# A change to a kernel

A Trainium2 kernel in raw Bass. Each change is traced through the code before it is run; then its result is given, and at the end why.

## The inputs

From the reference program:

~~~python
kernel_name = 'mk_adaln_d1_jaxref_r8_f18e88'
~~~

The reference program's inputs, by name, type and shape:

~~~text
L0_attn_hidden_states: float32 [8, 512, 128]
L0_attn_Wq: float32 [128, 128]
L0_attn_Wk: float32 [128, 128]
L0_attn_Wv: float32 [128, 128]
L0_attn_Wb: float32 [4, 128]
L0_attn_qconv_w: float32 [128, 4]
L0_attn_kconv_w: float32 [128, 4]
L0_attn_vconv_w: float32 [128, 4]
L0_attn_fir_short_w: float32 [4, 32, 3]
L0_attn_fir_long_w: float32 [4, 32, 63]
L0_attn_gate_w1: float32 [256, 160]
L0_attn_gate_b1: float32 [256]
L0_attn_gate_w2: float32 [16, 256]
L0_attn_log_temp: float32 [4]
L0_attn_base_bias: float32 [4, 4]
L0_attn_floor_raw: float32 [4, 4]
L0_attn_onorm_w: float32 [32]
L0_attn_Wo: float32 [128, 128]
L0_ffn_router_prob: float32 [4, 256, 4]
L0_ffn_norm_w: float32 [128]
L0_ffn_norm_b: float32 [128]
L0_ffn_q_w: float32 [128, 128]
L0_ffn_q_b: float32 [128]
L0_ffn_k_w: float32 [128, 128]
L0_ffn_k_b: float32 [128]
L0_ffn_v_w: float32 [128, 128]
L0_ffn_v_b: float32 [128]
L0_ffn_o_w: float32 [128, 128]
L0_ffn_o_b: float32 [128]
L0_c: float32 [8, 128]
L0_wmod: float32 [128, 768]
~~~

## The kernel

This version passes the check below. Parts that the changes do not touch are left out, as marked.

~~~python
from contextlib import ExitStack
import numpy as np
import concourse.bass as bass
from concourse import mybir
F32 = mybir.dt.float32
BF16 = mybir.dt.bfloat16
ALU = mybir.AluOpType
ACT = mybir.ActivationFunctionType
AX = mybir.AxisListType.X
P = 128
B, T, D = 8, 512, 128
NT = B * T // P
# ... lines 13 to 27 left out
        self.engine, self.sem, self.n = engine, sem, 0
    def link(self, ins):
        self.n += 1
        ins.then_inc(self.sem, 1)
        self.engine.wait_ge(self.sem, self.n)
# ... lines 33 to 37 left out
def build(nc, a, out, stop=99):
    with ExitStack() as ctx:
# ... lines 40 to 60 left out
        chain_act, chain_dve, chain_pool = sem("chain_act"), sem("chain_dve"), sem("chain_pool")
        order = {}
        def chain(engine, s):
            if s not in order:
                order[s] = [0]
            count = order[s]
            def link(ins):
                count[0] += 1
                ins.then_inc(s, 1)
                engine.wait_ge(s, count[0])
            return link
# ... lines 72 to 89 left out
        with nc.Block() as block:
# ... lines 91 to 101 left out
            def _(act):
# ... lines 103 to 111 left out
                act.preload_act_table_set("natural_log_exp_and_others")
                for g in range(4):
                    act.wait_ge(s_stats, g + 1)
                    link = chain(act, chain_act)
# ... lines 116 to 124 left out
            def _(dve):
                link = chain(dve, chain_dve)
# ... lines 127 to 161 left out
        with nc.Block() as block:
# ... lines 163 to 208 left out
            def _(dve):
                link = chain(dve, chain_dve)
# ... lines 211 to 254 left out
        with nc.Block() as block:
# ... lines 256 to 281 left out
            def _(act):
                act.preload_act_table_set("natural_log_exp_and_others")
# ... lines 284 to 344 left out
        def invert(engine, s, h0, h1):
            link = chain(engine, s)
# ... lines 347 to 357 left out
        with nc.Block() as block:
# ... lines 359 to 362 left out
            def _(pool):
                invert(pool, chain_pool, HD, H).then_inc(s_xp, 1)
# ... lines 365 to 556 left out
        with nc.Block() as block:
# ... lines 558 to 608 left out
            def _(dve):
                evacuate(dve, dve.tensor_copy, 1, s_cd, range(0, 8))
                link = chain(dve, chain_dve)
# ... lines 612 to 636 left out
        with nc.Block() as block:
# ... lines 638 to 645 left out
            def _(act):
                act.preload_act_table_set("natural_log_exp_and_others")
                link = chain(act, chain_act)
# ... lines 649 to 658 left out
            def _(dve):
                link = chain(dve, chain_dve)
# ... lines 661 to 697 left out
        with nc.Block() as block:
# ... lines 699 to 739 left out
            def _(dve):
                link = chain(dve, chain_dve)
# ... lines 742 to 773 left out
        kstack = [half(5 + k, 1) for k in range(3)]
# ... lines 775 to 806 left out
        with nc.Block() as block:
# ... lines 808 to 850 left out
            def _(act):
                act.preload_act_table_set("natural_log_exp_and_others")
# ... lines 853 to 860 left out
                link = chain(act, chain_act)
# ... lines 862 to 874 left out
            def _(pool):
                pool.tensor_copy(crep, bc(cT[:], 2, P)).then_inc(s_crep, 1)
                pool.wait_ge(s_pr, 1)
                for q in range(JQ):
                    link = chain(pool, chain_pool)
# ... lines 880 to 884 left out
                for k in (1, 2):
                    pool.memset(vaug[k][:, :, :, FD:FD + 1], 1.0)
                    pool.memset(vaug[k][:, :, :, FD + 1:], 0.0)
            @block.vector
            def _(dve):
                link = chain(dve, chain_dve)
                logit = slab[:, 8, 0:512].rearrange("p (n w) -> p n w", w=NP_)
                link(dve.tensor_reduce(gt[:, 0, :], logit, AX, ALU.max))
                dve.tensor_tensor(e, logit, bc(gt[:, 0, :], 2, NP_), ALU.subtract).then_inc(s_mx, 1)
                dve.wait_ge(s_ex, 1)
                link(dve.tensor_reduce(gt[:, 1, :], e, AX, ALU.add))
                link(dve.reciprocal(gt[:, 2, :], gt[:, 1, :]))
                link(dve.tensor_tensor(e, e, bc(gt[:, 2, :], 2, NP_), ALU.mult))
                link(dve.tensor_tensor(e.rearrange("p (j h) w -> p j (h w)", h=H), e.rearrange("p (j h) w -> p j (h w)", h=H),
                                       bc(fl, 1, C), ALU.max))
                link(dve.tensor_reduce(gt[:, 1, :], e, AX, ALU.add))
                link(dve.reciprocal(gt[:, 2, :], gt[:, 1, :]))
                dve.tensor_tensor(probs, e, bc(gt[:, 2, :], 2, NP_), ALU.mult).then_inc(s_pr, 1)
                dve.wait_ge(s_pr, 1)
                mixed = slab[:, 5, :]
                def normalise(q):
                    part, n = slice(1024 * q, 1024 * q + 1024), slice(32 * q, 32 * q + 32)
                    v3 = lambda t: t[:, part].rearrange("p (n d) -> p n d", d=DH)
                    dve.wait_ge(s_rr, q + 1)
                    dve.tensor_tensor(v3(mixed), v3(mixed), bc(gt[:, 6, n], 2, DH), ALU.mult).then_inc(s_mixn, 1)
                def square_sums(q):
                    part, n = slice(1024 * q, 1024 * q + 1024), slice(32 * q, 32 * q + 32)
                    dve.wait_ge(s_m1, q + 1)
                    dve.tensor_reduce(gt[:, 4, n], slab[:, 6, part].rearrange("p (n d) -> p n d", d=DH), AX, ALU.add).then_inc(s_ms, 1)
                for q in range(JQ):
                    part, n = slice(1024 * q, 1024 * q + 1024), slice(32 * q, 32 * q + 32)
                    v3 = lambda t: t[:, part].rearrange("p (n d) -> p n d", d=DH)
                    dve.tensor_tensor(v3(mixed), v3(short_c), bc(probs[:, n, 0], 2, DH), ALU.mult)
                    link(dve.tensor_tensor(v3(long_c), v3(long_c), bc(probs[:, n, 1], 2, DH), ALU.mult))
                    link(dve.tensor_tensor(mixed[:, part], mixed[:, part], long_c[:, part], ALU.add))
                    if q:
                        square_sums(q - 1)
                    dve.wait_ge(s_vp, 2 * q + 1)
                    link(dve.tensor_tensor(mixed[:, part], mixed[:, part], delta_c[:, part], ALU.add))
                    if q:
                        normalise(q - 1)
                    dve.wait_ge(s_vp, 2 * q + 2)
                    dve.tensor_tensor(mixed[:, part], mixed[:, part], v_c[:, part], ALU.add).then_inc(s_mix, 1)
                square_sums(JQ - 1)
                normalise(JQ - 1)
                dve.wait_ge(s_ga2, 1)
                for k in range(2):
                    half = slice(4 * k, 4 * k + 4)
                    o = bank[4 + k][:].rearrange("p (b n) -> p b n", b=4)
                    i = dve.tensor_copy(gab[:, half, :], o)
                link(i)
                gate_sign(dve, link, gaR, gab, gab)
                link(dve.tensor_scalar(woT, woT, onorm, None, ALU.mult))
                for b in range(B):
                    dve.tensor_tensor(gaR[:, b, :], gaR[:, b, :], woT, ALU.mult).then_inc(s_wog, 1)
                dve.wait_ge(s_me2, B)
                gate_sign(dve, link, modR[:, :, 2, :], gtmp, gtmp2)
                def aggregate(b):
                    dve.wait_ge(s_x1, b + 1)
                    for t in range(TPB * b, TPB * b + TPB):
                        i = dve.bn_aggr(mvx[:, t, :], stx[:, t, :])
                    return i
                dve.wait_ge(s_xagain, 16)
                for b in range(B):
                    dve.wait_ge(s_wp, b + 1)
                    tiles = slice(TPB * b, TPB * b + TPB)
                    link(dve.tensor_tensor(x1[:, tiles, :], x1[:, tiles, :], bank[b % 4][:].rearrange("p (t d) -> p t d", d=D),
                                           ALU.add))
                    for t in range(TPB * b, TPB * b + TPB):
                        i = dve.bn_stats(stx[:, t, :], x1[:, t, :])
                    i.then_inc(s_x1, 1)
                    if b:
                        aggregate(b - 1)
                link(aggregate(B - 1))
        if stop == 11:
            return dump(nc, sem, out, slab, [0, 5, 1, 7])
        lnx = slab[:, 10, 3136:3136 + NT]
        rx = slab[:, 10, 3168:3168 + NT]
        s_lnx, s_rx = sem("s_lnx"), sem("s_rx")
        scale = float(D) ** -0.5
# ... lines 965 to 970 stand in the diff
                pool.wait_ge(s_me2, B + 1)
            @block.scalar
            def _(act):
                act.preload_act_table_set("natural_log_exp_and_others")
                act.activation(lnx, mvx[:, :, 1], ACT.Ln, bias=eps_ln).then_inc(s_lnx, 1)
                act.wait_ge(s_lnx, 1)
                act.activation(rx, lnx, ACT.Exp, scale=-0.5).then_inc(s_rx, 1)
                act.wait_ge(s_rx, 1)
# ... lines 979 to 986 stand in the diff
        part_dram = nc.dram_tensor("qk_parts", (2, FH, FD, 3, T), BF16, kind="Internal").ap()
        m_dram = nc.dram_tensor("neg_max", (64, P), BF16, kind="Internal").ap()
        names = ("f_v1 f_r1 f_xh f_h2 f_v2 f_r2 f_xn f_tT f_xnT f_q f_qf f_k f_kf f_v f_V f_split f_spq f_spk f_stack "
                 "f_s1 f_max f_mm f_mT f_mr f_mw f_mq f_sT f_exp f_pv f_oc f_oT f_rc f_at f_aT f_attT f_op f_t1 f_y "
                 "f_out f_store f_ln f_ob f_st2 f_st3 f_rcy f_mh").split()
        s = {n: sem(n) for n in names}
        def attention(engine, stage):
            for k in (-2, -1):
                stage(k, k % 3, k + 2 < B, k + 1 >= 0, k >= 0)
            with engine.Fori(0, 2) as trip:
                for r in range(3):
                    stage(trip * 3 + r, r, True, True, True)
            for k in (6, 7):
                stage(k, k % 3, False, k + 1 < B, True)
        with nc.Block() as block:
            @block.sync
            def _(sp):
                def stage(k, r, do_a, do_m, do_b):
                    if do_a:
                        b, rb = k + 2, (r + 2) % 3
                        for n, (parts, stack, which, written) in enumerate(((qparts, qstack[rb], QP, "f_spq"),
                                                                            (kparts, kstack[rb], KP, "f_spk"))):
                            sp.wait_ge(s["f_split"], 2 * b + n + 1)
                            sp.dma_start(part_dram[n].rearrange("h d n t -> (h d) n t"), parts).then_inc(s[written], 16)
                            sp.wait_ge(s[written], 16 * b + 16)
                            for g in range(6):
                                sp.dma_start(stack[FD * g:FD * g + FD, :, :],
                                             part_dram[n, :, :, which[g], :].rearrange("h d t -> d h t")).then_inc(s["f_stack"], 16)
                    if do_m:
                        b, rb = k + 1, (r + 1) % 3
                        sp.wait_ge(s["f_mr"], b + 1)
                        sp.dma_start(m_dram, mT).then_inc(s["f_mw"], 16)
                        sp.wait_ge(s["f_mw"], 16 * b + 16)
                        sp.dma_start(qstack[rb][96:98, :, :], m_dram.rearrange("(n h t) q -> n h (t q)", n=2, h=FH)).then_inc(s["f_mq"], 16)
                    if do_b:
                        b = k
                        sp.wait_ge(s["f_out"], b + 1)
                        if isinstance(b, int):
                            dst, src = out[TPB * b:TPB * b + TPB], x1[:, TPB * b:TPB * b + TPB, :]
                        else:
                            dst, src = out[bass.ds(b * TPB, TPB)], x1[:, bass.ds(b * TPB, TPB), :]
                        sp.dma_start(dst.rearrange("t p d -> p t d"), src).then_inc(s["f_store"], 16)
                attention(sp, stage)
                sp.wait_ge(s["f_store"], 16 * B)
            @block.tensor
            def _(pe):
                misc, obank = bank[7], bank[6]
                def share(i):
                    return (30 * i) // 16, (30 * (i + 1)) // 16
                def stage(k, r, do_a, do_m, do_b):
                    a_, m_, b_ = k + 2, k + 1, k
                    ra, rm, rb = (r + 2) % 3, (r + 1) % 3, r
                    pa = {}
                    def pass1(n0, n1):
                        for n in range(n0, n1):
                            h, t = n // TPB, n % TPB
                            if n == 0:
                                pe.wait_ge(s["f_stack"], 192 * m_ + 192)
                            if not (n < 2 and isinstance(k, int) and k == -1):
                                pe.wait_ge(s["f_max"], 32 * m_ + n - 1)
                            pe.matmul(bank[n % 2][:], qstack[rm][0:96, h, P * t:P * t + P], kstack[rm][0:96, h, :],
                                      start=True, stop=True).then_inc(s["f_s1"], 1)
                    def scoresT(u, pr):
                        g, kt = u // 4, u % 4
                        n = 2 * u + pr
                        if n == 0:
                            pe.wait_ge(s["f_mq"], 16 * b_ + 16)
                        if n >= 2:
                            pe.wait_ge(s["f_exp"], 16 * b_ + n - 1)
                        for i in range(2):
                            h = 4 * g + 2 * pr + i
                            m = pe.matmul(bank[2 + 2 * pr + i][:], kstack[rb][0:98, h, P * kt:P * kt + P],
                                          qstack[rb][0:98, h, :], start=True, stop=True)
                        m.then_inc(s["f_sT"], 1)
                    def pv(u):
                        g, kt = u // 4, u % 4
                        if u == 0:
                            pe.wait_ge(s["f_V"], b_ + 1)
                        if kt == 0 and g == 1:
                            pe.wait_ge(s["f_oc"], 2 * b_ + 1)
                        pe.wait_ge(s["f_exp"], 16 * b_ + 2 * u + 2)
                        for i in range(4):
                            m = pe.matmul(obank[32 * i:32 * i + 32, :], vaug[rb][:, kt, 4 * g + i, :], pT[:, 4 * (u % 2) + i, :],
                                          start=kt == 0, stop=kt == 3)
                        m.then_inc(s["f_pv"], 1)
                    def otrans(g):
                        pe.wait_ge(s["f_oc"], 2 * b_ + g + 1)
                        for t in range(TPB):
                            m = pe.transpose(misc[:, P * t:P * t + P], oc[g][:, P * t:P * t + P], ident)
                        m.then_inc(s["f_oT"], 1)
                    def xtrans():
                        pe.wait_ge(s["f_xn"], a_ + 1)
                        for t in range(TPB):
                            m = pe.transpose(misc[:, P * t:P * t + P], xn2[:, P * t:P * t + P], ident)
                        m.then_inc(s["f_tT"], 1)
                    def proj(kind):
                        if kind == 0:
                            pe.wait_ge(s["f_xnT"], a_ + 1)
                            pe.matmul(misc[:], w2[:, 0, :], xnT[0], start=True, stop=True).then_inc(s["f_q"], 1)
                        elif kind == 1:
                            pe.wait_ge(s["f_qf"], a_ + 1)
                            pe.matmul(misc[:], w2[:, 1, :], xnT[0], start=True, stop=True).then_inc(s["f_k"], 1)
                        else:
                            pe.wait_ge(s["f_kf"], a_ + 1)
                            for t in range(TPB):
                                m = pe.matmul(misc[:, P * t:P * t + P], xnT[0][:, P * t:P * t + P], w2[:, 2, :], start=True, stop=True)
                            m.then_inc(s["f_v"], 1)
                    def atrans():
                        pe.wait_ge(s["f_at"], 2 * b_ + 2)
                        for t in range(TPB):
                            m = pe.transpose(misc[:, P * t:P * t + P], att[:, P * t:P * t + P], ident)
                        m.then_inc(s["f_aT"], 1)
                    def oproj():
                        pe.wait_ge(s["f_attT"], b_ + 1)
                        for t in range(TPB):
                            w = D >> t
                            m = pe.matmul(misc[:, P * t:P * t + w], attT[0:w, P * t:P * t + P], w2[0:w, 3, 0:w], start=True, stop=True)
                        m.then_inc(s["f_op"], 1)
                    for u in range(8):
                        for pr in range(2):
                            if do_m:
                                pass1(*share(2 * u + pr))
                            if do_b:
                                scoresT(u, pr)
                        if do_b and u:
                            pv(u - 1)
                        if do_a and u == 1:
                            xtrans()
                        if do_a and u in (2, 3, 4):
                            proj(u - 2)
                        if do_b and u == 6:
                            if do_a:
                                pe.wait_ge(s["f_V"], a_ + 1)
                            otrans(0)
                    if do_b:
                        pv(7)
                    if do_b:
                        pe.wait_ge(s["f_at"], 2 * b_ + 1)
                        otrans(1)
                    if do_m:
                        pass1(30, 32)
                    if do_b:
                        atrans()
                    if do_m:
                        pe.wait_ge(s["f_mm"], m_ + 1)
                        pe.transpose(obank[0:32, 0:64].bitcast(BF16), mm[:, 0:32], identb[:])
                        pe.transpose(obank[32:64, 0:64].bitcast(BF16), mm[:, 32:64], identb[:]).then_inc(s["f_mT"], 1)
                    if do_b:
                        oproj()
                    if do_m:
                        pe.wait_ge(s["f_mr"], m_ + 1)
                    if do_b:
                        pe.wait_ge(s["f_rcy"], b_ + 1)
                    elif do_a and do_m:
                        pe.wait_ge(s["f_V"], a_ + 1)
                attention(pe, stage)
# ... lines 1143 to 1149 stand in the diff
                    def rstd():
                        act.wait_ge(s["f_v2"], a_ + 1)
                        act.activation(rr[:, 0, :], mv3[:, :, 1], ACT.Ln, bias=eps_ln).then_inc(s["f_ln"], 1)
                        act.wait_ge(s["f_ln"], a_ + 1)
                        act.activation(rr[:, 1, :], rr[:, 0, :], ACT.Exp, scale=-0.5).then_inc(s["f_r2"], 1)
                    def exps(u):
                        for pr in range(2):
                            n = 2 * u + pr
                            act.wait_ge(s["f_sT"], 16 * b_ + n + 1)
                            if u >= 2:
                                act.wait_ge(s["f_pv"], 8 * b_ + u - 1)
                            src = wide[pr]
                            act.activation(pT[:, 4 * (u % 2) + 2 * pr:4 * (u % 2) + 2 * pr + 2, :], src, ACT.Exp).then_inc(s["f_exp"], 1)
                    def xevac():
                        act.wait_ge(s["f_tT"], a_ + 1)
                        for t in range(TPB):
                            w = D >> t
                            i = act.activation(xnT[0][0:w, P * t:P * t + P], misc[0:w, P * t:P * t + P], ACT.Identity,
                                               bias=cols[0:w, 1:2], scale=cols[0:w, 0:1])
                        i.then_inc(s["f_xnT"], 1)
                    def qkevac(kind):
                        if kind == 0:
                            act.wait_ge(s["f_q"], a_ + 1)
                            if not (static and k == -2):
                                act.wait_ge(s["f_split"], 2 * a_)
                            act.activation(qf, misc[:], ACT.Identity, bias=cols[:, 4:5], scale=scale).then_inc(s["f_qf"], 1)
                        else:
                            act.wait_ge(s["f_k"], a_ + 1)
                            act.activation(kf, misc[:], ACT.Identity, bias=cols[:, 3:4]).then_inc(s["f_kf"], 1)
                    def ocevac(g):
                        act.wait_ge(s["f_pv"], 8 * b_ + 4 * g + 4)
                        act.activation(oc[g], obank[:], ACT.Copy).then_inc(s["f_oc"], 1)
                    for u in range(8):
                        if do_b:
                            exps(u)
                            if u == 4:
                                ocevac(0)
                        if do_a and u == 0:
                            rstd()
                        if do_a and u == 1:
                            xevac()
                        if do_a and u in (2, 3):
                            qkevac(u - 2)
                    if do_b:
                        ocevac(1)
                        act.wait_ge(s["f_aT"], b_ + 1)
                        act.activation(attT, misc[:], ACT.Copy).then_inc(s["f_attT"], 1)
                    if do_m:
                        act.wait_ge(s["f_mT"], m_ + 1)
                        if not (static and k == -1):
                            act.wait_ge(s["f_mw"], 16 * m_)
                        act.activation(mT, obank[0:64, 0:64].bitcast(BF16), ACT.Copy).then_inc(s["f_mr"], 1)
                attention(act, stage)
            @block.gpsimd
            def _(pool):
                def batch(t, b, i=None):
                    if isinstance(b, int):
                        return t[:, b, i, :]
                    return t[:, bass.ds(b, 1), i, :].rearrange("p o d -> p (o d)")
                def stage(k, r, do_a, do_m, do_b):
                    a_, b_ = k + 2, k
                    static = isinstance(k, int)
                    h2 = h2buf[(r + 2) % 3]
                    link = lambda i, n: (i.then_inc(s["f_ob"], 1), pool.wait_ge(s["f_ob"], 9 * a_ + n))
                    if do_a:
                        v = lambda t: t.rearrange("p (t d) -> p t d", d=D)
                        pool.wait_ge(s["f_xh"], a_ + 1)
                        link(pool.tensor_tensor(v(xh2), v(xh2), bc(batch(modR, a_, 1), 1, TPB), ALU.mult), 1)
                        pool.tensor_tensor(v(h2), v(xh2), bc(batch(modR, a_, 0), 1, TPB), ALU.add).then_inc(s["f_h2"], 1)
                    if do_b:
                        if not do_a:
                            pool.wait_ge(s["f_y"], b_)
                        pool.tensor_tensor(t1, h2buf[r], obR, ALU.add).then_inc(s["f_t1"], 1)
                    round_ = lambda dst, src: pool.tensor_tensor(dst, src, one1.broadcast_to([P, T]), ALU.mult)
                    if do_a:
                        for n, (src, parts, ready, written) in enumerate(((qf, qparts, "f_qf", "f_spq"), (kf, kparts, "f_kf", "f_spk"))):
                            pool.wait_ge(s[ready], a_ + 1)
                            if not (static and k == -2):
                                pool.wait_ge(s[written], 16 * a_)
                            o = 1 + 4 * n
                            link(round_(parts[:, 0, :], src), o + 1)
                            link(pool.tensor_tensor(res, src, parts[:, 0, :], ALU.subtract), o + 2)
# ... lines 1232 to 1237 stand in the diff
                misc = bank[7]
                def batch(t, b):
                    if isinstance(b, int):
                        return t[:, TPB * b:TPB * b + TPB, :]
                    return t[:, bass.ds(b * TPB, TPB), :]
                def gb(b):
                    if isinstance(b, int):
                        return modR[:, b, 2, :]
                    return modR[:, bass.ds(b, 1), 2, :].rearrange("p o d -> p (o d)")
                def stage(k, r, do_a, do_m, do_b):
                    a_, m_, b_ = k + 2, k + 1, k
                    static = isinstance(k, int)
                    h2 = h2buf[(r + 2) % 3]
                    def maxima(n0, n1):
                        for n in range(n0, n1):
                            dve.wait_ge(s["f_s1"], 32 * m_ + n + 1)
                            dve.tensor_reduce(mx[:, n:n + 1], bank[n % 2][:], AX, ALU.max).then_inc(s["f_max"], 1)
                    def statistics(src, st, mv, name, tag, between):
                        for t in range(TPB):
                            i = dve.bn_stats(st[:, t, :], src(t))
                        i.then_inc(s[tag], 1)
                        dve.wait_ge(s[tag], a_ + 1)
                        between()
                        for t in range(TPB):
                            i = dve.bn_aggr(mv[:, t, :], st[:, t, :])
                        i.then_inc(s[name], 1)
                    def x1tile(t):
                        if static:
                            return x1[:, TPB * a_ + t, :]
                        return x1[:, bass.ds(a_ * TPB + t, 1), :].rearrange("p o d -> p (o d)")
                    def normed(dst, src, mean, rstd, done):
                        for t in range(TPB):
                            i = dve.tensor_scalar(dst[:, P * t:P * t + P], src(t), mean(t), rstd(t), ALU.subtract, ALU.mult)
                        i.then_inc(s[done], 1)
                    def column(x, t):
                        if static:
                            return x[:, TPB * a_ + t:TPB * a_ + t + 1]
                        return x[:, bass.ds(a_ * TPB + t, 1)]
                    def onorm_(g):
                        dve.wait_ge(s["f_oT"], 2 * b_ + g + 1)
                        o = misc[:].rearrange("p (t h d) -> p t h d", t=TPB, h=4)
                        dve.reciprocal(rc[:, g, :, :], o[:, :, :, FD]).then_inc(s["f_rc"], 1)
                        dve.wait_ge(s["f_rc"], 2 * b_ + g + 1)
                        dst = att.rearrange("p (t h d) -> p t h d", t=TPB, h=FH)[:, :, 4 * g:4 * g + 4, :]
                        for t in range(TPB):
                            i = dve.tensor_tensor(dst[:, t], o[:, t, :, 0:FD], bc(rc[:, g, t, :], 2, FD), ALU.mult)
                        i.then_inc(s["f_at"], 1)
                    def final():
                        dve.wait_ge(s["f_t1"], b_ + 1)
                        dve.wait_ge(s["f_op"], b_ + 1)
                        for t in range(TPB):
                            w = D >> t
                            i = dve.tensor_tensor(t1[:, P * t:P * t + w], t1[:, P * t:P * t + w], misc[:, P * t:P * t + w], ALU.add)
                        i.then_inc(s["f_rcy"], 1)
                        dve.wait_ge(s["f_rcy"], b_ + 1)
                        v = lambda t: t.rearrange("p (t d) -> p t d", d=D)
                        dve.tensor_tensor(v(outbuf[0]), v(t1), bc(gb(b_), 1, TPB), ALU.mult).then_inc(s["f_y"], 1)
                        dve.wait_ge(s["f_y"], b_ + 1)
                        dve.tensor_tensor(batch(x1, b_), v(outbuf[0]), batch(x1, b_), ALU.add).then_inc(s["f_out"], 1)
                    if do_a:
                        normed(xh2, x1tile, lambda t: column(mvx[:, :, 0], t), lambda t: column(rx, t), "f_xh")
                    for u in range(8):
                        if do_m:
                            maxima((30 * u) // 8 + (u == 1 and do_a), (30 * (u + 1)) // 8)
                        if do_a and u == 0:
                            dve.wait_ge(s["f_h2"], a_ + 1)
                            tile = lambda t: h2[:, P * t:P * t + P]
                            statistics(tile, st3, mv3, "f_v2", "f_st3", lambda: do_m and maxima(3, 4))
                            dve.wait_ge(s["f_r2"], a_ + 1)
                            normed(xn2, tile, lambda t: mv3[:, t, 0:1], lambda t: rr[:, 1, t:t + 1], "f_xn")
                        if do_a and u == 5:
                            dve.wait_ge(s["f_v"], a_ + 1)
                            dst = vaug[(r + 2) % 3][:, :, :, 0:FD]
                            dve.tensor_tensor(dst, misc[:].rearrange("p (t h d) -> p t h d", t=TPB, h=FH),
                                              bc(vbR.rearrange("p (h d) -> p h d", h=FH), 1, TPB), ALU.add).then_inc(s["f_V"], 1)
                        if do_b and u == 7:
                            onorm_(0)
                    if do_b:
                        onorm_(1)
                    if do_m:
                        maxima(30, 32)
                        dve.wait_ge(s["f_max"], 32 * m_ + 32)
                        if not (static and k == -1):
# ... lines 1321 to 1401 left out
~~~

## The check

Each version is built for the chip and then run in the instruction-level simulator with its race detector on. The run must end, and the outputs must be finite and agree with the reference within bounds. A version can fail by a data race, a semaphore race, a deadlock, NaN or inf, wrong values, a read of memory that it has not written, or a refusal by the build. The simulator fills memory that was never written with NaN and refuses most reads of bytes that still belong to an earlier tile.

## Change 1, to the kernel above

~~~diff
--- before.py
+++ after.py
@@ -965,6 +965,8 @@
         with nc.Block() as block:
             @block.gpsimd
             def _(pool):
+                link = chain(pool, chain_pool)
+                link(pool.memset(kstack[0][96:98, 5:, :], 1.0))
                 pool.memset(xnT[0], 0.0)
                 pool.memset(vaug[0][:, :, :, FD:FD + 1], 1.0)
                 pool.memset(vaug[0][:, :, :, FD + 1:], 0.0).then_inc(s_me2, 1)
@@ -979,8 +981,7 @@
             @block.vector
             def _(dve):
                 link = chain(dve, chain_dve)
-                for k in range(3):
-                    dve.memset(kstack[k][96:98, :, :], 1.0)
+                dve.memset(kstack[0][96:98, 0:5, :], 1.0)
                 link(dve.tensor_scalar(cols[:, 4:5], cols[:, 2:3], scale, None, ALU.mult))
         QP = (0, 0, 1, 1, 0, 2)
         KP = (0, 1, 0, 1, 2, 0)
@@ -1143,7 +1144,6 @@
             @block.scalar
             def _(act):
                 misc, obank = bank[7], bank[6]
-                act.preload_act_table_set("natural_log_exp_and_others")
                 def stage(k, r, do_a, do_m, do_b):
                     a_, m_, b_ = k + 2, k + 1, k
                     static = isinstance(k, int)
@@ -1232,6 +1232,11 @@
                             link(round_(parts[:, 1, :], res), o + 3)
                             link(pool.tensor_tensor(res, res, parts[:, 1, :], ALU.subtract), o + 4)
                             round_(parts[:, 2, :], res).then_inc(s["f_split"], 1)
+                    if static and k == -1:
+                        pool.wait_ge(s["f_split"], 2 * a_ + 2)
+                        links = chain(pool, chain_pool)
+                        for n in (1, 2):
+                            links(pool.memset(kstack[n][96:98, :, :], 1.0))
                 attention(pool, stage)
             @block.vector
             def _(dve):
~~~

### Trace

1. Hunk by hunk.
   - Setup block, pool: a chained memset of `kstack[0][96:98, 5:, :]`, using `chain_pool`.
   - Setup block, DVE: the loop over three `kstack` buffers becomes one memset of `kstack[0][96:98, 0:5, :]`.
   - Attention block, scalar: `act.preload_act_table_set` is removed.
   - Attention block, pool: at static `k == -1`, a wait on `f_split` and two chained memsets of `kstack[1]` and `kstack[2]`, rows 96:98.

2. Coverage of `kstack[0]`. The head index is the middle dimension; `h = 4 * g + 2 * pr + i` runs 0 to 7. DVE writes heads 0 to 4 and pool writes 5 to 7, so all eight are written and the byte ranges are disjoint. Both writes are in the setup block; the first reader of rows 96:98 is `scoresT` at k=0 in the next block. The old DVE memset crossed the same block boundary without a semaphore of its own, and pool additionally waits on its link. Covered.

3. Legality. Memset is a GpSimd operation on SBUF, two partitions starting at 96, owned by one Q7 core. The dtype and row range are what DVE wrote, and no PSUM is touched. Nothing here is illegal.

4. Semaphore `chain_pool`. `order` keeps one count per semaphore, so a new `chain(pool, chain_pool)` continues the old number. Each link increments once and waits for that number on the same engine. The printed earlier uses also run on pool. Could the Fori body repeat such a link with a frozen count? The guard is `static and k == -1`; the loop passes a non-int `k`, so the new code is emitted once, before the loop. Counts stay exact.

5. The new wait, `f_split >= 2 * a_ + 2` with a_=1, asks for 4. Increments: two at k=-2, two at k=-1, all issued by pool earlier in its stream. Their own waits on `f_qf`, `f_kf` and the `f_spq`/`f_spk` stores precede them as before. Value 4 is reached without anything later on pool, so this does not block.

6. Do the late memsets collide with traffic on `kstack[1]` or `kstack[2]` during k=-2 and k=-1? SP writes `stack[FD * g:FD * g + FD]` for six g. The operand sizes in `pass1` end at 96, so the DMAs fill partitions 0 to 95. `pass1` reads `[0:96]`. Only `scoresT` reads `[0:98]`, and `do_b` is false for k<0. At k=0 it reads `kstack[0]`. Could another buffer alias those two rows? Anything writing them after setup would have destroyed the ones that the passing code placed at setup. No collision follows from the printed lines.

7. Is `kstack[1]` ordered before PE reads it at k=1? Pool waits on both links, then at k=0 (a_=2) issues `f_h2` to 3. DVE waits `f_h2 >= 3`, runs `statistics`, raising `f_v2`; ACT `rstd` waits on it and raises `f_r2`; DVE waits, then `normed` raises `f_xn` to 3. PE at k=0, u=1 runs `xtrans`, waiting `f_xn >= 3`. PE reads `kstack[1]` only at k=1, later in its stream. The chain is complete, and every link is a wait on completion.

8. `kstack[2]` is first read with row 98 as its bound at k=2, one stage later, so the same chain covers it. At k=3 to 7 the rows are reused; the DMAs stop at partition 95, so the ones persist. At k=7, rb=1 still holds them.

9. Could the delay deadlock pool against the others? DVE at k=-1 waits for pool's `f_h2`, ACT and SP for `f_split`, both incremented before the memsets. The memsets themselves wait for no other engine. It costs time only.

10. The removed preload. The attention block uses Ln, Exp, Identity and Copy. The setup block's scalar program preloads `natural_log_exp_and_others` and then runs Ln and Exp; no activation in between changes it. The Trainium skill says that set holds both exp and ln, that copy and identity are fillers in every set, and that a back-end pass puts loads before activations needing them. Does a missing set enter the loop? The active set is already the right one, so neither trip meets a different table. How the builder itself tracks this is not printed.

11. Weighing: the riskiest access is PE's k=1 read of `kstack[1][96:98]`, ordered by `pe.wait_ge(s["f_xn"], a_ + 1)` at k=0. The preload removal leaves a small doubt. No fault was found, so a pass is forecast.

Verdict before the run: it passes the check (chance of passing: 85 in 100).

### Result

The version passed the check.

## Why change 1 passed

A near version failed with a data race:

~~~text
RaceCondition: Serialization hazard (Pool instruction with Q7 core 0 writing SBUF partitions 96-111 then Pool instruction with Q7 core 6 writing SBUF partitions 96-111): the earlier instruction is Pool instruction #125 and engine Pool is only synchronized with Pool instructions through #124 when the current instruction issues; two Q7 cores both reading, or both writing, the same 16 SBUF partitions at the same time can corrupt data and hang the Pool engine (seen on trn2 hardware). Make the Pool engine wait for the earlier instruction's completion before it issues the current one.
Earlier instruction:
[cut]
~~~

From that version to this one:

~~~diff
--- before.py
+++ after.py
@@ -966,5 +966,6 @@
             @block.gpsimd
             def _(pool):
-                pool.memset(kstack[0][96:98, 5:, :], 1.0)
+                link = chain(pool, chain_pool)
+                link(pool.memset(kstack[0][96:98, 5:, :], 1.0))
                 pool.memset(xnT[0], 0.0)
                 pool.memset(vaug[0][:, :, :, FD:FD + 1], 1.0)
@@ -1233,6 +1234,8 @@
                             round_(parts[:, 2, :], res).then_inc(s["f_split"], 1)
                     if static and k == -1:
+                        pool.wait_ge(s["f_split"], 2 * a_ + 2)
+                        links = chain(pool, chain_pool)
                         for n in (1, 2):
-                            pool.memset(kstack[n][96:98, :, :], 1.0)
+                            links(pool.memset(kstack[n][96:98, :, :], 1.0))
                 attention(pool, stage)
             @block.vector
~~~

The place most open to breakage is the Pool queue around the memsets that start at partition 96. In those, Q7 core 0 serves partitions 96-111. In a Pool instruction that starts at partition 0, core 6 serves them. The Trainium skill's GPSIMD page says completion does not hold back the next Pool instruction, so queue order alone does not keep two cores apart. That two cores must not write the same 16 partitions at once is the message's rule.

In setup, `link(pool.memset(kstack[0][96:98, 5:, :], 1.0))` increments `chain_pool` and waits before `pool.memset(xnT[0], 0.0)`, whose 128-partition write gives core 6 those partitions. The near version had the bare memset. Its message, core 0 writing 96-111 and then core 6, with #125 not yet waited for, likely names this pair.

At `k == -1` the danger is on both sides. `pool.wait_ge(s["f_split"], 2 * a_ + 2)` waits for 4, the last `round_` write, before core 0 starts. The `links` waits complete the two memsets before the k=0 multiply on `xh2`. The near version had neither; its run reports only one hazard, so these other pairs were not run separately.

Data also reaches its reader: `f_h2`, `f_v2`, `f_r2` and `f_xn` lead from the late memsets to PE.

On a chip. No chip run of this version is shown, and a pass in the simulator leaves that open.

The trace in hindsight. The forecast was right. One sentence of step 7 is false as written: PE does not read `kstack[1]` only at k=1, since `pass1` at k=0 (`rm` is 1) already reads its rows 0:96. The rows 96:98 that the memsets write are first read at k=1, so the step's conclusion holds. Steps 2 and 7 decided the data side: heads 0-4 and 5-7 cover `kstack[0]`, and `f_xn` at 3 precedes PE's read at k=1. The Q7 hazard was never raised: step 3 noted one core but did not compare it with the core serving 96-111 in neighbouring instructions, and step 5 treated the `f_split` wait only as a possible block. Step 6 rested partly on unprinted aliasing, and step 10 left the builder's table tracking open. The pass settles the aliasing for the simulator only.

To carry over. When a Pool memset starting at a nonzero partition is added, work out which Q7 core serves each 16 partitions in it and in the Pool instructions before and after it in its block, and look for a completion wait or an explicit drain wherever the cores differ and both write the same 16 partitions.
